# A change to a kernel

A Trainium2 kernel in raw Bass for eight cores. Each change is traced through the code before it is run; then its result is given, and at the end why.

## The kernel

This version passes the check below. Parts that the changes do not touch are left out, as marked.

~~~python
import concourse.bass as bass
from concourse import mybir
from contextlib import ExitStack
import numpy as np
F32 = mybir.dt.float32
BF16 = mybir.dt.bfloat16
ALU = mybir.AluOpType
ACT = mybir.ActivationFunctionType
AXX = mybir.AxisListType.X
B, L, D = 8, 512, 128
H, DK, CH = 4, 32, 32
NCH = L // CH
FIR_S, FIR_L = 5, 64
NS = 16
NT = L // 128
TAPS = 5
NF = L // 2 + 3
NC = NF + 4
NE, HE = 8, 64
PAD = 4
# ... lines 21 to 26 stand in the diff
    p = np.arange(128)
# ... lines 28 to 81 left out
for _name, _v in shape_tables().items():
    TAT[_name] = (_n, _v.shape[1])
    _n += _v.shape[1]
# ... lines 85 to 98 stand in the diff
        n[0] += 1
        ins.then_inc(sem, 1)
        eng.wait_ge(sem, n[0])
    return link
class Mem:
    def __init__(self, nc, ctx):
        sb = lambda n, s, d=F32: ctx.enter_context(nc.sbuf_tensor(n, s, d))
        self.w = sb("weights", [128, WCOLS])
        self.t = sb("tables", [128, TCOLS])
# ... lines 108 to 112 left out
        self.small = sb("small", [128, 128])
# ... lines 114 to 117 left out
        self.xd = sb("x_experts", [128, L])
        self.hd = sb("h_experts", [128, L])
        self.work = sb("work", [128, 76, L])
        self.rows = nc.dram_tensor("scan_rows", (4, 128, 2 * L), F32)
        self.dft = self.work[:, DWORK:DWORK + 5, :].rearrange("p a n -> p (a n)")[:, 0:2 * NT * NF].rearrange("p (a t n) -> p a t n", a=2, t=NT)
        self.fw = self.work[:, DWORK + 5:DWORK + 25, :].rearrange("p (t k) n -> p t k n", t=TAPS)
# ... lines 124 to 131 stand in the diff
    def W(self, name):
        a, n = WAT[name]
        return self.w[:, a:a + n]
    def T(self, name):
        a, n = TAT[name]
        return self.t[:, a:a + n]
    def s(self, i):
        return self.work[:, i, :]
# ... lines 140 to 143 left out
    def __init__(self, m, h):
        self.m, self.h_no, self.L, self.NT = m, h, L // 2, NT // 2
        self.cols = slice(self.L * h, self.L * h + self.L)
        self.ones, self.small, self.sel, self.W, self.T = m.ones, m.small, m.sel, m.W, m.T
        self.xd, self.hd = m.xd[:, self.cols], m.hd[:, self.cols]
        self.ps = [m.ps[4 * h + i % 4][:, 0:self.L] for i in range(8)]
    def s(self, i):
        return self.m.work[:, i, self.cols]
# ... lines 152 to 157 left out
        _, i, p = due.pop(due.index(min(due, key=lambda x: x[:2])))
# ... lines 159 to 161 left out
class Stream:
    def __init__(self, *stages, pace=1.0):
        self.stages, self.pace = stages, pace
        self.engines = [e for e in COMPUTE if any(e in progs for _, (_, progs) in stages)]
    def program(self, engine, eng, sems, met):
        for i, (start, (_, progs)) in enumerate(self.stages):
            if i and engine in self.engines:
# ... lines 169 to 188 stand in the diff
    yield 0
    if loaded:
        pe.wait_ge(m.loads["x"], 16)
# ... lines 192 to 233 left out
    prep, sm = prep_of(m), m.small
    AT = 45
    def vector(v, S):
        yield AT
        link = linker(v, S["chain"])
# ... lines 239 to 264 left out
    def scalar(a, S):
        yield AT + 1
        a.wait_ge(S["sp_in"], 1)
        nc.scalar.activation(sm[:, 90:91], sm[:, 89:90], ACT.Exp).then_inc(S["exps"], 1)
        nc.scalar.activation(sm[:, 93:97], m.W("res"), ACT.Exp, scale=-1.0).then_inc(S["exps"], 1)
        nc.scalar.activation(sm[:, 97:98], m.W("sw"), ACT.Exp, scale=-1.0).then_inc(S["exps"], 1)
        nc.scalar.activation(sm[:, 23:87], m.W("Alog"), ACT.Exp).then_inc(S["exps"], 1)
        a.wait_ge(S["exps"], 4)
        nc.scalar.activation(sm[:, 91:92], sm[:, 90:91], ACT.Ln, bias=sm[:, 122:123]).then_inc(S["exps"], 2)
        a.wait_ge(S["projected"], 1)
        nc.scalar.activation(m.inp_basis[:, :], m.ps[7][:, 0:256], ACT.Copy)
        yield AT + 60
        a.wait_ge(S["decay_rows"], 1)
        nc.scalar.activation(m.a_rep[:, :], m.ps[5][:, 0:64], ACT.Copy)
# ... lines 279 to 288 left out
        rates = sm[:, 23:87].rearrange("p (a g r) -> p a g r", a=4, r=4)
        for b in range(4):
            for r in range(4):
                last = nc.tensor.matmul(m.ps[5][32 * r:32 * r + 32, 16 * b:16 * b + 16], m.T("ident")[:, 32 * b:32 * b + 32], rates[:, :, :, r], start=True, stop=True)
        last.then_inc(S["decay_rows"], 1)
    def gpsimd(g, S):
        yield 0
        g.wait_ge(m.loads["tables"], 16)
        nc.gpsimd.tensor_copy(m.sel[:, 0:8, :].rearrange("p q (r c) -> p (q r) c", c=32), m.T("ident_st").unsqueeze(2).to_broadcast([128, 32, 32]))
        nc.gpsimd.tensor_copy(m.sel[:, 8:16, :].rearrange("p n (e c) -> p (n e) c", e=2), m.T("ident")[:, 0:16].unsqueeze(2).to_broadcast([128, 16, 64]))
# ... lines 299 to 303 left out
AU = 10
# ... lines 305 to 310 stand in the diff
def st_over_chunks(mask):
    return mask.unsqueeze(1).to_broadcast([128, NCH, 32])
def l0_inputs(nc, m, d):
# ... lines 314 to 356 left out
    def vector(v, S):
        yield 0
        link = linker(v, S["chain"])
# ... lines 360 to 387 left out
        nc.vector.transpose(m.s(KT), m.s(KN))
# ... lines 389 to 395 stand in the diff
    GRP = NCH // 2
    gcol = lambda g: slice(256 * g, 256 * g + 256)
# ... lines 398 to 408 left out
    halves = lambda bank: m.ps[bank][:, :].rearrange("p (a t) -> p a t", a=2)
    QK = m.work[:, QN:KB + 1:KB - QN, :]
    R = m.work[:, KBT:KBT + 2, :]
    XR = m.work[:, XR_ST:XR_ST + 2, :]
# ... lines 413 to 419 stand in the diff
        multiplied = [0]
# ... lines 421 to 427 stand in the diff
            if multiplied[0] == PE_TAPS:
# ... lines 429 to 497 left out
    def vector(v, S):
        yield 0
        link = linker(v, S["link"])
# ... lines 501 to 519 left out
            link(nc.vector.tensor_tensor(ch(m.s(XST)[:, gc]), ch(m.s(ZST)[:, gc]), gmask("ident_st"), ALU.add))
# ... lines 521 to 528 left out
                nc.vector.tensor_tensor(ch(m.s(ZST)[:, gc]), ch(m.s(WST)[:, gc]), gmask("ident_st"), ALU.add).then_inc(S["z_plus"], 1)
# ... lines 530 to 552 left out
            nc.vector.scalar_tensor_tensor(ch(m.s(XTST)[:, gc]), ch(m.s(XST)[:, gc]), -1.0, gmask("ident_st"), ALU.mult, ALU.add).then_inc(S["pt"], 1)
# ... lines 554 to 570 left out
        nc.vector.tensor_tensor(m.s(FL), m.s(FL), m.ps[FIR_PS][:, :], ALU.add).then_inc(S["fir_sum"], 1)
# ... lines 572 to 578 stand in the diff
            a.wait_ge(S["nat"], g + 1)
            nc.scalar.activation(m.s(ATT_ST)[:, gcol(g)], halves(GRAM_PS[g])[:, 0, :], ACT.Copy).then_inc(S["att_sb"], 1)
# ... lines 581 to 589 left out
        for g in range(2):
            a.wait_ge(S["pt"], g + 1)
            n0, n1 = GRP * g, min(GRP * g + GRP, NCH - 1)
            nc.scalar.activation(m.s(ST_ALL)[:, 32 * n0 + 32:32 * n1 + 32], halves(KWU_PS[g])[:, 1, 0:32 * (n1 - n0)], ACT.Copy).then_inc(S["ku_sb"], 1)
        for g in range(2):
            a.wait_ge(S["g_st"], g + 1)
# ... lines 596 to 605 stand in the diff
def l0_gate(nc, m):
    vs = m.work[:, VS:VS + 2, :].rearrange("p a n -> p (a n)")[:, 64:64 + L]
    streams = (m.s(SHORT), m.s(FL), m.s(DELTA), vs)
# ... lines 609 to 645 left out
            last = nc.tensor.transpose(m.ps[1][0:16, 128 * t:128 * t + 128], pr[:, 16 * t:16 * t + 16], m.T("ident"))
# ... lines 647 to 657 left out
    def scalar(a, S):
# ... lines 659 to 686 left out
        nc.scalar.activation(m.s(T2), m.s(T2), ACT.Exp, scale=-0.5).then_inc(S["o_rstd"], 1)
    def vector(v, S):
# ... lines 689 to 694 stand in the diff
        nc.vector.tensor_tensor(m.s(ST)[32:48, :], m.ps[2][0:16, :], m.s(M2)[0:16, :], ALU.subtract).then_inc(S["stats"], 1)
# ... lines 696 to 730 left out
    def tensor(pe, S):
        yield 0
        yield from ln_tensor(nc, pe, S, m, m.x[:, :], (0, 1, 2), (0, 1))
        pe.wait_ge(S["h_ready"], 1)
        for i in range(2):
            nc.tensor.matmul(m.ps[2 + i][:, :], m.mixw[:, 2 * i, :], m.h, start=True, stop=False)
            nc.tensor.matmul(m.ps[2 + i][:, :], m.mixw[:, 2 * i + 1, :], m.hp[:, PAD - 1:PAD - 1 + L], start=False, stop=True).then_inc(S["rk"], 1)
        yield 16
        pe.wait_ge(S["k_act"], 1)
        nc.tensor.matmul(m.ps[4][:, :], m.W("Wvf"), m.s(K2), start=True, stop=True).then_inc(S["kv"], 1)
    def scalar(a, S):
        yield 0
        yield from ln_scalar(nc, a, S, m, (0, 1, 2), (0, 1))
        yield 11
        a.wait_ge(S["rk"], 1)
        nc.scalar.activation(m.s(R), m.ps[2][:, :], ACT.Tanh, scale=0.5).then_inc(S["r"], 1)
        a.wait_ge(S["rk"], 2)
        nc.scalar.activation(m.s(K), m.ps[3][:, :], ACT.Relu).then_inc(S["relu"], 1)
    def vector(v, S):
        yield 0
        yield from ln_vector(nc, v, S, m, m.x[:, :], m.h, (0, 1, 2), (0, 1))
        yield 15
        v.wait_ge(S["relu"], 1)
        nc.vector.tensor_tensor(m.s(K2), m.s(K), m.s(K), ALU.mult).then_inc(S["k_act"], 1)
        yield 17
        v.wait_ge(S["kv"], 1)
        v.wait_ge(S["r"], 1)
        nc.vector.scalar_tensor_tensor(m.s(R), m.s(R), 1.0, m.ps[4][:, :], ALU.add, ALU.mult).then_inc(S["rv"], 1)
        v.wait_ge(S["rv"], 1)
        nc.vector.scalar_tensor_tensor(m.x[:, :], m.s(R), 0.5, m.x[:, :], ALU.mult, ALU.add)
    return "ffn", {"tensor": tensor, "vector": vector, "scalar": scalar}
C_PC = 3
C_X1, C_ZS, C_ROWS = 4, 8, 10
C_XT, C_XP, C_T = 18, 20, 23
C_ACC = 33
C_CREP, C_H, C_DBU, C_HC = 0, (4, 5, 31), (22, 75), 23
C_XC = (18, 19, 20, 21)
C_YQ, C_U = 35, 35
YW = NC + 4
# ... lines 770 to 777 stand in the diff
    xt = m.work[:, C_XT:C_XT + 2, :].rearrange("p a n -> p (a n)")
    pc = m.work[:, C_PC, :].bitcast(BF16).rearrange("p (e n) -> p e n", e=2)
    i4 = [(e, k) for e in range(2) for k in range(2)]
    yq, xt4 = channel_spectra(m), xt.rearrange("p (t c) -> p t c", t=NT)
    SPLIT, SKIP = ((28, 29), (27, 30)), 0
    def near(r):
        y = yq[:, 2 * r:2 * r + 2, :]
        return [(m.combos[:, q, 2 * r:2 * r + 2, :], y[:, :, 2 + off:2 + off + NC], y[:, :, 2 - off:2 - off + NC], op)
                for q, (off, op) in enumerate([(o, op) for op in (ALU.add, ALU.subtract) for o in (1, 2)])]
# ... lines 787 to 794 left out
    def tensor(pe, S):
# ... lines 796 to 827 left out
        for i, (e, k) in enumerate(i4):
# ... lines 829 to 834 stand in the diff
        for k in range(2):
# ... lines 836 to 857 left out
        for pair in ((0, 1), (2, 3)):
# ... lines 859 to 867 left out
    def vector(v, S):
        yield 0
        link = linker(v, S["chain"])
# ... lines 871 to 886 left out
        link(nc.vector.memset(yq[:, 2:4, YW - 2:YW], 0.0))
        v.wait_ge(S["spectra"], 4)
# ... lines 889 to 895 stand in the diff
        yield 34
# ... lines 897 to 900 left out
        for i in range(4):
            yield 39 + i
            if i == 2:
                v.wait_ge(S["xd"], 2)
                split(nc.vector, link, 1)
# ... lines 906 to 917 stand in the diff
        nc.gpsimd.memset(yq[:, 0:2, 0:2], 0.0)
        link(nc.gpsimd.memset(yq[:, 0:2, YW - 2:YW], 0.0))
        g.wait_ge(S["spectra"], 2)
# ... lines 921 to 927 stand in the diff
            g.wait_ge(S["skip"], 2 * k + 2)
# ... lines 929 to 941 stand in the diff
# ... lines 942 to 945 left out
# ... lines 946 to 952 stand in the diff
    h_of, dbu_of = (lambda i: hs[i % len(hs)]), (lambda i: dbus[i % len(dbus)])
    da_of = lambda i: m.ps[DA_PS[i % 2]]
    units = ([("conv", o, part) for o in range(4) for part in ("odd", "even")]
             + [("chan", t, 0) for t in range(NT)] + [("time", j, part) for j in range(4) for part in ("odd", "even")])
    CONV, CHAN, TIME = 0, 8, 12
    width = {"conv": NC, "chan": L, "time": HALF}
    bank = lambda i: m.ps[UNIT_PS[i % 2]]
# ... lines 960 to 970 stand in the diff
        odd = b == "odd"
# ... lines 972 to 997 stand in the diff
            spent += cost(x)
            if closes(x):
# ... lines 1000 to 1006 stand in the diff
        for q in range(4 * len(PHASES)):
            k, e = PHASES[q // 4]
            i, b, buf = 2 * e + k, q % 4, q % len(REPS)
            sp.wait_ge(m.moved[f"out{i}"], 16)
            if q < len(REPS):
                if buf >= 2:
                    sp.wait_ge(m.moved[f"out{buf - 2}"], 16)
            else:
                sp.wait_ge(S["dbu"], last_tile(q - len(REPS)) + 1)
                sp.wait_ge(S["da"], last_tile(q - len(REPS)) + 1)
            rows = m.rows[i, 32 * b:32 * b + 32, :].unsqueeze(0).to_broadcast([4, 32, 2 * L])
            pair = REPS[buf]
            sp.dma_start(m.work[:, pair[0]:pair[1] + 1, :].rearrange("p a n -> p (a n)"), rows).then_inc(m.moved[f"in{buf}"], 16)
    def tensor(pe, S):
        yield 0
        def b_rows(g):
            _, e, ng, _ = tile_of(GROUP * g)
            if g >= 2:
                pe.wait_ge(S["dbu"], GROUP * (g - 1))
            nc.tensor.matmul(m.ps[B_PS[g % 2]][:, :], m.sel[0:96, ng, :], pc[0:96, e, :], start=True, stop=True).then_inc(S["b_rows"], 1)
        def c_rows(g):
            _, e, ng, _ = tile_of(GROUP * g)
# ... lines 1029 to 1041 stand in the diff
            g = i // GROUP
# ... lines 1043 to 1045 left out
            for unit, first, end in plan[i]:
# ... lines 1047 to 1049 left out
                for j in range(first, end):
# ... lines 1051 to 1059 stand in the diff
        def c_copy(g):
            a.wait_ge(S["c_rows"], g + 1)
            if g >= 2:
                a.wait_ge(S["hc"], GROUP * (g - 1))
            nc.scalar.activation(m.s(C_CREP + g % 2), m.ps[C_PS][:, :], ACT.Copy).then_inc(S["c_sb"], 1)
# ... lines 1065 to 1071 stand in the diff
                out = m.s(C_TH[p % 2])[:, 0:w]
# ... lines 1073 to 1081 left out
        def finish(i):
            kind, p, _ = units[i]
            th = m.s(C_TH[p % 2])
            if kind == "conv":
                a.wait_ge(S["combined"], p + 1)
                nc.scalar.activation(th, xc(p), ACT.Tanh, bias=m.small[:, 104 + p:105 + p], scale=0.5).then_inc(S["tanh"], 1)
                a.wait_ge(S["tanh"], p + 1)
                nc.scalar.activation(xc(p), xc(p), ACT.Identity, bias=m.W("fftb")[:, p:p + 1]).then_inc(S["gated"], 1)
# ... lines 1090 to 1096 stand in the diff
                if i >= 2:
# ... lines 1098 to 1106 left out
            for unit in ends[i - LEAVE] if i >= LEAVE else []:
# ... lines 1108 to 1117 stand in the diff
            if ng == 0:
                v.wait_ge(*loaded(i))
# ... lines 1120 to 1123 left out
        for i in range(TILE_COUNT):
            if i + 1 < TILE_COUNT:
                dbu(i + 1)
            _, e, _, _ = tile_of(i)
            v.wait_ge(S["dbu"], i + 1)
            v.wait_ge(S["da"], i + 1)
            if i >= len(hs):
# ... lines 1131 to 1141 stand in the diff
        def combine(unit):
            kind, p, _ = units[unit]
            odd, out = m.s(C_TH[p % 2]), xc(p)
# ... lines 1145 to 1150 left out
            nc.gpsimd.tensor_tensor(out[:, 0:HALF], out[:, 0:HALF], odd[:, 0:HALF], plus).then_inc(S["combined"], 1)
        def finish(unit):
# ... lines 1153 to 1160 stand in the diff
                    g.wait_ge(S["summed"], i - 7)
                nc.gpsimd.tensor_tensor(hc(i), h_of(i), m.s(C_CREP + i // GROUP % 2), ALU.mult).then_inc(S["hc"], 1)
            for unit in evens(i - LEAVE, ("conv", "time")):
# ... lines 1164 to 1215 stand in the diff
TILES = 4
# ... lines 1217 to 1219 left out
def l1_route(nc, m):
    NT, L = m.NT, m.L
    tok = m.s(SG)
    lg, mx, eq, m2, pk = tok[:, 0:8 * NT], tok[:, 32:32 + NT], tok[:, 40:40 + 8 * NT], tok[:, 36:36 + NT], tok[:, 128:128 + 32 * NT]
    picked, total = tok[:, 76:76 + NT], tok[:, 80:80 + NT]
# ... lines 1225 to 1243 left out
            last = nc.tensor.transpose(m.ps[6][0:32, 128 * t:128 * t + 128], pk[:, 32 * t:32 * t + 32], m.T("ident"))
# ... lines 1245 to 1275 left out
        link = linker(v, S["chain"])
# ... lines 1277 to 1306 left out
    col = {"a": 0, "b": 1, "g": 2}
    place = {"a": SA, "g": SG}
    bank = lambda i: m.ps[i % TILES]
    HALT_TILE = 5
    outs = [[(w, s) for w in kinds for s in range(3)] for kinds in ("bg", "bag")]
    before = (0, len(outs[0]))
# ... lines 1313 to 1375 left out
        link = linker(v, S["chain"])
        bias = lambda s: m.W("s2b")[:, 1:2] if s == 0 else m.small[:, 125:126]
# ... lines 1378 to 1429 left out
def l1_refine(nc, m, out_dram):
    H0, RES, OUT = HID, HM, HM + 1
    def tensor(pe, S):
        yield 0
        for k in range(2):
            nc.tensor.matmul(m.ps[5 + k][:, :], m.W("r1")[:, 128 * k:128 * k + 128], m.s(INT), start=True, stop=True).then_inc(S["hid"], 1)
        yield 3
        for k in range(2):
            pe.wait_ge(S["gelu"], k + 1)
            last = nc.tensor.matmul(m.ps[7][:, :], m.W("r2")[:, 128 * k:128 * k + 128], m.s(H0 + k), start=(k == 0), stop=(k == 1))
        last.then_inc(S["refined"], 1)
    def scalar(a, S):
        yield 1
        for k in range(2):
            a.wait_ge(S["hid"], k + 1)
            nc.scalar.activation(m.s(H0 + k), m.ps[5 + k][:, :], ACT.Gelu, bias=m.W("r1b")[:, k:k + 1]).then_inc(S["gelu"], 1)
    def vector(v, S):
        yield 0
        nc.vector.tensor_tensor(m.s(RES), m.xd, m.hd, ALU.add).then_inc(S["res"], 1)
        yield 6
        v.wait_ge(S["refined"], 1)
        nc.vector.tensor_scalar(m.s(OUT), m.ps[7][:, :], m.W("r2b"), m.W("iw"), ALU.add, ALU.mult).then_inc(S["scaled"], 1)
        v.wait_ge(S["scaled"], 1)
        v.wait_ge(S["res"], 1)
        nc.vector.tensor_tensor(m.xd, m.s(OUT), m.s(RES), ALU.add).then_inc(S["done"], 1)
    def sync(sp, S):
        yield 8
        sp.wait_ge(S["done"], 1)
        sp.dma_start(out_dram[:, :, m.cols].rearrange("o c t -> (o c) t"), m.xd).then_inc(m.m.stores[m.h_no], 16)
        sp.wait_ge(m.m.stores[m.h_no], 16)
    return f"refine{m.h_no}", {"tensor": tensor, "vector": vector, "scalar": scalar, "sync": sync}
# ... lines 1461 to 1495 stand in the diff
        for name in ("dft", "inverse_dft"):
# ... lines 1497 to 1516 stand in the diff
    A = lambda n: g["L0_attn_" + n]
    F = lambda n: g["L0_ffn_" + n]
    C = lambda n: g["L1_attn_" + n]
    E = lambda n: g["L1_ffn_" + n]
    z = lambda *s: np.zeros(s, np.float32)
    rows = lambda a: np.tile(np.reshape(a, (1, -1)), (128, 1))
# ... lines 1523 to 1583 left out
    fw = C("fft_conv_w").transpose(2, 1, 0)
# ... lines 1585 to 1608 left out
~~~

## The check

Each version is built for the chip and then run in the instruction-level simulator with its race detector on. The run must end, and the outputs must be finite and agree with the reference within bounds. A version can fail by a data race, a semaphore race, a deadlock, NaN or inf, wrong values, a read of memory that it has not written, or a refusal by the build. The simulator fills memory that was never written with NaN and refuses most reads of bytes that still belong to an earlier tile.

## Change 1, to the kernel above

~~~diff
--- before.py
+++ after.py
@@ -21,6 +21,7 @@
 DWORK = 39
 SP_CAP = 40.0
 LAG = 14
+STAGE_SEMS = 34
 GELU_TANH = "gelu_and_others"
 LN_EXP = "natural_log_exp_and_others"
 def shape_tables():
@@ -85,14 +86,25 @@
 TCOLS = _n
 LOADS = ("x", "prep", "taps", "tables", "w_first", "w_rest", "basis", "taps_fft", "edges", "dft", "inverse_dft")
 W_FIRST = WAT["inp"][0]
-REPS = ((6, 7), (73, 74), (10, 11), (12, 13), (14, 15), (16, 17))
+REPS = ((73, 74), (10, 11), (12, 13), (14, 15), (6, 7), (16, 17))
 MOVES = tuple(f"out{i}" for i in range(4)) + tuple(f"in{i}" for i in range(len(REPS)))
+MARKS = ("diag", "delta", "du")
 class Sems(dict):
     def __init__(self, nc, stack, stage):
         self.nc, self.stack, self.stage = nc, stack, stage
     def __missing__(self, name):
         self[name] = self.stack.enter_context(self.nc.semaphore(f"{self.stage}_{name}"))
         return self[name]
+class StageSems(dict):
+    def __init__(self, pool):
+        self.pool = pool
+    def __missing__(self, name):
+        self[name] = self.pool[len(self)]
+        return self[name]
+    def numbers(self):
+        nums = [x.num for x in self.pool]
+        assert sorted(nums) == list(range(min(nums), max(nums) + 1))
+        return range(min(nums), max(nums) + 1)
 def linker(eng, sem):
     n = [0]
     def link(ins):
@@ -124,8 +136,8 @@
         self.combos = self.work[:, DWORK + 25:DWORK + 34, :].rearrange("p a n -> p (a n)")[:, 0:16 * NC].rearrange("p (q k n) -> p q k n", q=4, k=4)
         self.loads = Sems(nc, ctx, "loaded")
         self.stores = Sems(nc, ctx, "stored")
-        self.moved = Sems(nc, ctx, "moved")
-        for names, group in ((LOADS, self.loads), (range(2), self.stores), (MOVES, self.moved)):
+        self.moved, self.marks = Sems(nc, ctx, "moved"), Sems(nc, ctx, "mark")
+        for names, group in ((LOADS, self.loads), (range(2), self.stores), (MOVES, self.moved), (MARKS, self.marks)):
             for name in names:
                 group[name]
         self.ps = [ctx.enter_context(nc.psum_tensor(f"ps{i}", [128, 512], F32)) for i in range(8)]
@@ -169,20 +181,30 @@
                 yield start
                 eng.drain().then_inc(met, 1)
                 eng.wait_ge(met, i * len(self.engines))
+                if isinstance(sems[i - 1], StageSems) and engine == "gpsimd":
+                    eng.sem_clear(sems[i - 1].numbers())
+            elif i and engine in progs:
+                yield start
+                eng.wait_ge(met, i * len(self.engines))
             if engine in progs:
                 for t in progs[engine](eng, sems[i]):
                     yield start + self.pace * t
+def stage_sems(nc, stack, stream, count):
+    if "gpsimd" not in stream.engines or len(stream.stages) == 1:
+        return [Sems(nc, stack, name) for _, (name, _) in stream.stages]
+    pools = [[stack.enter_context(nc.semaphore(f"pool{side}_{i}")) for i in range(count)] for side in range(2)]
+    return [StageSems(pools[i % 2]) for i in range(len(stream.stages))]
 def run_block(nc, *streams):
     streams = [x if isinstance(x, Stream) else Stream((0, x)) for x in streams]
     with ExitStack() as st:
-        sems = [[Sems(nc, st, name) for _, (name, _) in x.stages] for x in streams]
+        sems = [stage_sems(nc, st, x, STAGE_SEMS) for x in streams]
         mets = [st.enter_context(nc.semaphore(f"stage_met_{i}")) for i in range(len(streams))]
         with nc.Block() as block:
             for engine, open_ in (("sync", block.sync), ("tensor", block.tensor), ("vector", block.vector),
                                   ("scalar", block.scalar), ("gpsimd", block.gpsimd)):
                 if any(engine in progs for x in streams for _, (_, progs) in x.stages):
                     open_(lambda eng, engine=engine: emit(eng, [x.program(engine, eng, sems[i], mets[i]) for i, x in enumerate(streams)]))
-        nums = [x.num for group in sems for S in group for x in S.values()] + [x.num for x in mets]
+        nums = [x.num for group in sems for S in group for x in (S.pool if isinstance(S, StageSems) else S.values())] + [x.num for x in mets]
         nc.gpsimd.sem_clear(range(min(nums), max(nums) + 1))
         nc.all_engine_barrier()
 def ln_tensor(nc, pe, S, m, x, scr, banks, loaded=0):
@@ -305,6 +327,8 @@
 XR_ST, WU_ST = 0, 9
 SHORT, DELTA, FL = 8, 5, 14
 DIAG = 20
+def diagonals(m):
+    return m.work[:, DIAG:DIAG + PE_TAPS // 4 + 1, :].rearrange("p a (k c) -> p (a k) c", c=128)
 FIR_BETWEEN = {"gram": 8, "z": 2, "y": 2, "xr": 2, "axr": 2, "wu": 3, "kwu": 3}
 PE_TAPS_BETWEEN = {"z": 2, "y": 2, "xr": 4, "axr": 4, "wu": 4, "kwu": 4}
 PE_TAPS = 3 * (PE_TAPS_BETWEEN["z"] + PE_TAPS_BETWEEN["y"]) + sum(PE_TAPS_BETWEEN[w] for w in ("xr", "axr", "wu", "kwu"))
@@ -389,7 +413,16 @@
         nc.vector.transpose(m.s(KBT), m.s(KB))
         v.wait_ge(m.loads["tables"], 16)
         v.wait_ge(m.loads["w_first"], 16)
-    return "qkv", {"sync": sync, "tensor": tensor, "vector": vector, "scalar": scalar}
+    def gpsimd(g, S):
+        yield 18
+        diag = diagonals(m)
+        g.wait_ge(m.loads["tables"], 16)
+        g.wait_ge(m.loads["w_first"], 16)
+        for first, end in ((0, PE_TAPS // 2), (PE_TAPS // 2, PE_TAPS)):
+            w = m.W("fir_l")[:, FIR_L - PE_TAPS + first:FIR_L - PE_TAPS + end]
+            shape = [128, end - first, 128]
+            nc.gpsimd.tensor_tensor(diag[:, first:end, :], m.T("ident").unsqueeze(1).to_broadcast(shape), w.unsqueeze(2).to_broadcast(shape), ALU.mult).then_inc(m.marks["diag"], 1)
+    return "qkv", {"sync": sync, "tensor": tensor, "vector": vector, "scalar": scalar, "gpsimd": gpsimd}
 def l0_delta(nc, m):
     vp = m.work[:, VS:VS + 2, :].rearrange("p a n -> p (a n)")
     cols = lambda n: slice(32 * n, 32 * n + 32)
@@ -413,7 +446,7 @@
     WU = m.work[:, WU_ST:WU_ST + 2, :]
     low, high = m.T("row_low")[:, 0:1], m.T("row_high")[:, 0:1]
     FIR_PS = 6
-    diag = m.work[:, DIAG:DIAG + PE_TAPS // 4 + 1, :].rearrange("p a (k c) -> p (a k) c", c=128)
+    diag = diagonals(m)
     tap_input = lambda n, k: vp[:, 64 - (n - 1) + k:64 - (n - 1) + k + L]
     def tensor(pe, S):
         yield 0
@@ -421,7 +454,7 @@
         def long_taps(k):
             for j in range(multiplied[0], multiplied[0] + k):
                 if j == 0 or j == PE_TAPS // 2:
-                    pe.wait_ge(S["diag"], 1 + (j > 0))
+                    pe.wait_ge(m.marks["diag"], 1 + (j > 0))
                 last = nc.tensor.matmul(m.ps[FIR_PS][:, :], diag[:, j, :], tap_input(FIR_L, FIR_L - PE_TAPS + j),
                                         start=(j == 0), stop=(j == PE_TAPS - 1))
             multiplied[0] += k
@@ -572,7 +605,7 @@
         v.wait_ge(S["o"], 1)
         v.wait_ge(S["au_sb"], 2)
         link(nc.vector.tensor_tensor(m.s(AU)[:, 32:L], m.s(AU)[:, 32:L], m.ps[GS_PS][:, 32:L], ALU.add))
-        nc.vector.transpose(m.s(DELTA), m.s(AU))
+        nc.vector.transpose(m.s(DELTA), m.s(AU)).then_inc(m.marks["delta"], 1)
     def scalar(a, S):
         yield 0
         for g in range(2):
@@ -596,10 +629,6 @@
             nc.scalar.activation(m.s(AU)[:, gcol(g)], halves(AWU_PS[g])[:, 1, :], ACT.Copy).then_inc(S["au_sb"], 1)
     def gpsimd(g_, S):
         yield 0
-        for first, end in ((0, PE_TAPS // 2), (PE_TAPS // 2, PE_TAPS)):
-            w = m.W("fir_l")[:, FIR_L - PE_TAPS + first:FIR_L - PE_TAPS + end]
-            shape = [128, end - first, 128]
-            nc.gpsimd.tensor_tensor(diag[:, first:end, :], m.T("ident").unsqueeze(1).to_broadcast(shape), w.unsqueeze(2).to_broadcast(shape), ALU.mult).then_inc(S["diag"], 1)
         g_.wait_ge(S["att_sb"], 2)
         nc.gpsimd.tensor_tensor(ch(m.s(ATT_ST)), ch(m.s(ATT_ST)), st_over_chunks(m.T("causal_st")), ALU.mult).then_inc(S["attn"], 1)
     return "delta", {"tensor": tensor, "vector": vector, "scalar": scalar, "gpsimd": gpsimd}
@@ -689,6 +718,7 @@
         yield 0
         link = linker(v, S["chain"])
         nc.vector.memset(m.s(ST), 0.0).then_inc(S["st_zero"], 1)
+        yield 13
         v.wait_ge(S["st_zero"], 1)
         v.wait_ge(S["mean_sq"], 1)
         v.wait_ge(S["stats"], 3)
@@ -770,8 +800,20 @@
 def channel_spectra(m):
     return m.work[:, C_YQ:C_YQ + 3, :].rearrange("p a n -> p (a n)")[:, 0:4 * YW].rearrange("p (k n) -> p k n", k=4)
 C_TH = (2, 32)
+ROW_ORDER = [2 * e + k for k in range(2) for e in range(2)]
+def load_rows(sp, m, q):
+    i, b, buf = ROW_ORDER[q // 4], q % 4, q % len(REPS)
+    pair = m.work[:, REPS[buf][0]:REPS[buf][1] + 1, :].rearrange("p a n -> p (a n)")
+    for r in range(4):
+        sp.dma_start(pair[32 * r:32 * r + 32, :], m.rows[i, 32 * b:32 * b + 32, :]).then_inc(m.moved[f"in{buf}"], 16)
 delta_of = lambda m, i: m.s(C_ROWS + 2 * i)
 du_of = lambda m, i: m.s(C_ROWS + 2 * i + 1)
+CONV_Q = {"odd": ((3, 4), (0, 1, 2)), "even": ((0, 1, 2), (3, 4))}
+UNIT_PS = (6, 7)
+def conv_products(m, o, part):
+    yq, col = channel_spectra(m), slice(128 * o, 128 * o + 128)
+    near = lambda q, k: m.combos[:, q - 1, k, :] if q else yq[:, k, 2:2 + NC]
+    return [(m.fw[:, (2, 1, 0, 3, 4)[q], k, col], near(q, k)) for k in range(4) for q in CONV_Q[part][k // 2]]
 def l1_inputs(nc, m):
     XZ_PS, XT_PS, XDBL_PS, DT_PS, DFT_PS = (2, 3, 4, 0), (1, 2), (3, 1), (2, 4, 0, 3), (5, 6, 7, 5)
     xp = m.work[:, C_XP:C_XP + 3, :].rearrange("p a n -> p (a n)")[:, 0:2 * (L + 8)].rearrange("p (k n) -> p k n", k=2)
@@ -829,6 +871,16 @@
             pe.wait_ge(S["xd"], e + 1)
             nc.tensor.matmul(m.ps[DT_PS[i]][:, :], m.W("dtproj")[:, 256 * e + 128 * k:256 * e + 128 * k + 128], m.s(C_T + 8 + e),
                              start=True, stop=True).then_inc(S["dt"], 1)
+        yield 40
+        pe.wait_ge(S["spectra"], 4)
+        for part, bank in zip(("odd", "even"), UNIT_PS):
+            ps = conv_products(m, 0, part)
+            for j, (w, y) in enumerate(ps):
+                if part == "odd" and j == 0:
+                    pe.wait_ge(S["near0"], 4)
+                if part == "odd" and j == 4:
+                    pe.wait_ge(S["near1"], 4)
+                nc.tensor.matmul(m.ps[bank][:, 0:NC], w, y, start=(j == 0), stop=(j == len(ps) - 1))
     def scalar(a, S):
         yield 0
         yield from ln_scalar(nc, a, S, m, (0, 1, 2), (0, 1))
@@ -889,7 +941,7 @@
         y = yq[:, 2:4, :]
         link(nc.vector.tensor_scalar(y[:, :, 2 + NF:6 + NF], y[:, :, 6:2:-1], -1.0, None, ALU.mult))
         for out, a, b, op in near(1):
-            nc.vector.tensor_tensor(out, a, b, op)
+            nc.vector.tensor_tensor(out, a, b, op).then_inc(S["near1"], 1)
         v.wait_ge(S["xz_used"], 4)
         for k in range(2):
             link(nc.vector.tensor_reduce(m.small[:, 100 + k:101 + k], m.s(C_ZS + k), AXX, ALU.max))
@@ -906,12 +958,25 @@
             v.wait_ge(S["sp_ln"], i + 1)
             nc.vector.scalar_tensor_tensor(delta_of(m, i), m.ps[DT_PS[i]][:, :], m.W("dtb")[:, i:i + 1], m.s(C_T + i), ALU.add, ALU.max).then_inc(S["delta"], 1)
             v.wait_ge(S["delta"], i + 1)
-            nc.vector.tensor_tensor(du_of(m, i), delta_of(m, i), m.s(C_X1 + i), ALU.mult).then_inc(S["du"], 1)
+            nc.vector.tensor_tensor(du_of(m, i), delta_of(m, i), m.s(C_X1 + i), ALU.mult).then_inc(m.marks["du"], 1)
     def sync(sp, S):
-        for i in range(4):
-            yield 40 + i
-            sp.wait_ge(S["du"], i + 1)
+        def store(i):
+            sp.wait_ge(m.marks["du"], i + 1)
             sp.dma_start(m.rows[i, :, :].rearrange("p (a n) -> p a n", a=2), m.work[:, C_ROWS + 2 * i:C_ROWS + 2 * i + 2, :]).then_inc(m.moved[f"out{i}"], 16)
+        yield 40
+        store(0)
+        store(1)
+        sp.wait_ge(m.moved["out0"], 16)
+        load_rows(sp, m, 0)
+        load_rows(sp, m, 1)
+        yield 42
+        store(2)
+        sp.wait_ge(m.moved["out1"], 16)
+        load_rows(sp, m, 2)
+        yield 43
+        store(3)
+        sp.wait_ge(m.moved["out2"], 16)
+        load_rows(sp, m, 3)
     def gpsimd(g, S):
         yield 0
         link = linker(g, S["pool_chain"])
@@ -921,7 +986,7 @@
         y = yq[:, 0:2, :]
         link(nc.gpsimd.tensor_copy(y[:, :, 2 + NF:6 + NF], y[:, :, 6:2:-1]))
         for out, a, b, op in near(0):
-            nc.gpsimd.tensor_tensor(out, a, b, op)
+            nc.gpsimd.tensor_tensor(out, a, b, op).then_inc(S["near0"], 1)
         g.wait_ge(S["xd"], 1)
         split(nc.gpsimd, link, 0)
         for k in range(2):
@@ -929,13 +994,12 @@
             nc.gpsimd.tensor_tensor(m.s(C_ACC + k), m.s(C_ACC + k), m.s(SKIP + k), ALU.add)
     return "proj", {"sync": sync, "tensor": tensor, "vector": vector, "scalar": scalar, "gpsimd": gpsimd}
 def l1_core(nc, m):
-    yq = channel_spectra(m)
     pc = m.work[:, C_PC, :].bitcast(BF16).rearrange("p (e n) -> p e n", e=2)
     u = m.work[:, C_U:C_U + 4, :]
     xc = lambda o: m.s(C_XC[o])
     sq = xc
     HALF = L // 2 + 1
-    DA_PS, B_PS, C_PS, SUM_PS, UNIT_PS = (0, 1), (2, 3), 4, 5, (6, 7)
+    DA_PS, B_PS, C_PS, SUM_PS, OUT_PS = (0, 1), (2, 3), 4, 5, 6
     TILE_COUNT, GROUP = 64, 4
     GROUPS = TILE_COUNT // GROUP
     PHASES = [(k, e) for k in range(2) for e in range(2)]
@@ -946,7 +1010,7 @@
     rep_no = lambda i: 4 * (i // 16) + i % 4
     last_tile = lambda q: 16 * (q // 4) + 12 + q % 4
     pair_of = lambda i: REPS[rep_no(i) % len(REPS)]
-    loaded = lambda i: (m.moved[f"in{rep_no(i) % len(REPS)}"], 16 * (rep_no(i) // len(REPS) + 1))
+    loaded = lambda i: (m.moved[f"in{rep_no(i) % len(REPS)}"], 64 * (rep_no(i) // len(REPS) + 1))
     hs = (m.s(C_H[0]), m.s(C_H[1]), m.s(C_H[2]), m.xd[:, :])
     dbus = (m.s(C_DBU[0]), m.s(C_DBU[1]), m.hd[:, :])
     hc = lambda i: m.s(C_HC + i % 8)
@@ -960,11 +1024,7 @@
     def products(i):
         kind, a, b = units[i]
         if kind == "conv":
-            col = slice(128 * a, 128 * a + 128)
-            near = lambda q, k: m.combos[:, q - 1, k, :] if q else yq[:, k, 2:2 + NC]
-            sums, diffs = (0, 1, 2), (3, 4)
-            qs = (diffs, sums) if b == "odd" else (sums, diffs)
-            return [(m.fw[:, (2, 1, 0, 3, 4)[q], k, col], near(q, k)) for k in range(4) for q in qs[k // 2]]
+            return conv_products(m, a, b)
         if kind == "chan":
             return [(xc(k)[:, 128 * a:128 * a + 128], m.inv[:, k, :]) for k in range(4)]
         c, r = a // 2, a % 2
@@ -972,26 +1032,27 @@
         col = 128 * c + 256 * (r != odd)
         return [(u[:, t, col:col + 128], m.dft[:, int(odd), t, 0:HALF]) for t in range(NT)]
     cut = lambda unit, size: [(unit, j, min(j + size, len(products(unit)))) for j in range(0, len(products(unit)), size)]
-    order = [(CONV, 0, 4), (CONV + 1, 0, 6), (CONV, 4, 10), (CONV + 1, 6, 10)]
-    order += [x for i in range(CONV + 2, CHAN) for x in cut(i, 5)]
+    EARLY = 2
+    order = [x for i in range(CONV + EARLY, CHAN) for x in cut(i, 5)]
     order += [(CHAN, 0, 2), (CHAN + 1, 0, 2), (CHAN, 2, 3), (CHAN + 1, 2, 3), (CHAN, 3, 4), (CHAN + 1, 3, 4)]
     order += [x for i in range(CHAN + 2, len(units)) for x in cut(i, 2)]
     closes = lambda x: x[2] == len(products(x[0]))
     LEAVE, FINISH = 1, 3
     def operands(unit, first, end):
         kind = units[unit][0]
-        free = [("unit_out", unit - 1, unit - 2, LEAVE + 1)] if unit >= 2 and first == 0 else []
+        free = [("unit_out", unit - 1, unit - 2, LEAVE + 1)] if first == 0 else []
         if kind == "chan":
             return free + [("xc", end, 2 * end - 1, FINISH + 3)]
         if kind == "time":
             return free + [("unit_out", CHAN + end, CHAN + end - 1, LEAVE + 2)]
         return free
     cost = lambda x: (x[2] - x[1]) * width[units[x[0]][0]]
-    total, spent, ended, todo = sum(map(cost, order)), 0, {}, list(order)
+    total, spent, ended, todo = sum(map(cost, order)), 0, {u_: -1 for u_ in range(EARLY)}, list(order)
+    SPECTRAL_END = 52
     plan = []
     for i in range(TILE_COUNT):
         plan.append([])
-        share = total * min(1, (i + 1) / (TILE_COUNT - 8))
+        share = total * min(1, (i + 1) / SPECTRAL_END)
         while todo and spent + cost(todo[0]) / 2 <= share and all(ended.get(u_, i) + lag <= i for _, _, u_, lag in operands(*todo[0])):
             x = todo.pop(0)
             plan[-1].append(x)
@@ -1000,7 +1061,16 @@
                 ended[x[0]] = i
     assert not todo, (todo, plan[-1])
     LAST = TILE_COUNT + FINISH
-    ends = [[x[0] for x in p if closes(x)] for p in plan] + [[] for _ in range(LAST)]
+    ends = [[u_ for u_ in range(len(units)) if ended[u_] == i] for i in range(TILE_COUNT)] + [[] for _ in range(LAST)]
+    ends[0] = list(range(EARLY)) + ends[0]
+    squared = [ended[TIME + 4 * k + 3] + FINISH for k in range(2)]
+    POWER, MAG, STATS, RSTD, RATE, OUT, PROJ = (1, 2, 3, 4, 5, 6, 7)
+    step = lambda what, k: squared[k] + what
+    assert step(PROJ, 1) < TILE_COUNT, squared
+    HALF_SUM = TILE_COUNT // 2 + 6
+    sm = m.small
+    area = m.s(DWORK + 33)[:, 256:400]
+    stat = lambda what, k: area[:, 8 * what + k:8 * what + k + 1]
     evens = lambda i, kinds: [x for x in ends[i] if i >= 0 and units[x][0] in kinds and units[x][2] == "even"] if i >= 0 else []
     def sync(sp, S):
         yield 0
@@ -1029,13 +1099,22 @@
             if g:
                 pe.wait_ge(S["c_sb"], g)
             nc.tensor.matmul(m.ps[C_PS][:, :], m.sel[0:96, 4 + ng, :], pc[0:96, e, :], start=True, stop=True).then_inc(S["c_rows"], 1)
+        def skip(k):
+            if k:
+                pe.wait_ge(S["y"], 1)
+            nc.tensor.matmul(m.ps[SUM_PS][:, :], m.T("ident"), m.s(C_ACC + k), start=True, stop=False)
+        def project(k, what, first=False, last=False):
+            return nc.tensor.matmul(m.ps[OUT_PS][:, :], m.W("outp")[:, 128 * k:128 * k + 128], what, start=first, stop=last)
         def add(g):
-            if g == GROUPS // 2:
-                pe.wait_ge(S["half_summed"], 1)
+            if g in (0, GROUPS // 2):
+                skip(int(g > 0))
             for i in range(GROUP * g, GROUP * g + GROUP):
-                pe.wait_ge(S["hc"], i + 1)
+                if i < TILE_COUNT - 1:
+                    pe.wait_ge(S["hc"], i + 1)
+                else:
+                    pe.wait_ge(S["hc_last"], 1)
                 q = slice(32 * (i % 4), 32 * (i % 4) + 32)
-                nc.tensor.matmul(m.ps[SUM_PS][q, :], m.T("ident_st"), hc(i), start=(i % 32 < 4), stop=(i % 32 >= 28)).then_inc(S["summed"], 1)
+                nc.tensor.matmul(m.ps[SUM_PS][q, :], m.T("ident_st"), hc(i), start=False, stop=(i % 32 >= 28)).then_inc(S["summed"], 1)
         b_rows(0)
         c_rows(0)
         for i in range(TILE_COUNT):
@@ -1051,9 +1130,20 @@
                     last = nc.tensor.matmul(bank(unit)[:, 0:width[units[unit][0]]], ps[j][0], ps[j][1], start=(j == 0), stop=(j == len(ps) - 1))
                 if end == len(ps):
                     last.then_inc(S["unit"], 1)
+            for k in range(2):
+                if i == step(PROJ, k):
+                    if k == 0:
+                        pe.wait_ge(S["unit_out"], len(units))
+                    pe.wait_ge(S["branch"], k + 1)
+                    project(k, sq(2 * k), first=(k == 0))
+                    if k:
+                        pe.wait_ge(S["y"], 1)
+                        project(0, m.s(C_ACC))
             if i % GROUP == 2 and g:
                 add(g - 1)
         add(GROUPS - 1)
+        pe.wait_ge(S["y"], 2)
+        project(1, m.s(C_ACC + 1), last=True).then_inc(S["proj"], 1)
     def scalar(a, S):
         yield 0
         a.wait_ge(S["halves"], 1)
@@ -1065,7 +1155,8 @@
         def leave(i):
             kind, p, b = units[i]
             w = width[kind]
-            a.wait_ge(S["unit"], i + 1)
+            if i >= EARLY:
+                a.wait_ge(S["unit"], i + 1 - EARLY)
             if kind == "chan":
                 out = u[:, p, :]
             elif b == "odd":
@@ -1090,7 +1181,22 @@
                 nc.scalar.activation(th, th, ACT.Identity, bias=m.small[:, 108:109], scale=0.5).then_inc(S["gated"], 1)
             else:
                 a.wait_ge(S["combined"], 4 + p + 1)
-                nc.scalar.activation(sq(p), sq(p), ACT.Square)
+                nc.scalar.activation(sq(p), sq(p), ACT.Square).then_inc(S["squares"], 1)
+        def magnitude(k):
+            if k == 0:
+                nc.scalar.preload_act_table_set(LN_EXP)
+            a.wait_ge(S["power"], k + 1)
+            nc.scalar.activation(sq(2 * k), sq(2 * k), ACT.Ln, bias=m.small[:, 109:110]).then_inc(S["mag_log"], 1)
+            a.wait_ge(S["mag_log"], k + 1)
+            nc.scalar.activation(sq(2 * k), sq(2 * k), ACT.Exp, scale=0.5).then_inc(S["mag"], 1)
+        def rstd(k):
+            a.wait_ge(S["stats"], k + 1)
+            nc.scalar.activation(stat(2, k), stat(1, k), ACT.Ln, bias=m.small[:, 120:121], scale=sm[:, 116 + k:117 + k]).then_inc(S["std_log"], 1)
+            a.wait_ge(S["std_log"], k + 1)
+            nc.scalar.activation(stat(3, k), stat(2, k), ACT.Exp, scale=-0.5).then_inc(S["rstd"], 1)
+        def branch(k):
+            a.wait_ge(S["rates"], k + 1)
+            nc.scalar.activation(sq(2 * k), sq(2 * k), ACT.Identity, bias=stat(6, k), scale=stat(4, k)).then_inc(S["branch"], 1)
         for i in range(LAST):
             if i < TILE_COUNT:
                 k, e, ng, b = tile_of(i)
@@ -1108,10 +1214,20 @@
                 leave(unit)
             for unit in evens(i - FINISH, ("conv", "time")):
                 finish(unit)
+            for k in range(2):
+                for what, do in ((MAG, magnitude), (RSTD, rstd), (OUT, branch)):
+                    if i == step(what, k):
+                        do(k)
     def vector(v, S):
         yield 0
-        nc.vector.tensor_scalar(m.small[:, 104:108], m.W("fftb"), 0.5, None, ALU.mult)
-        nc.vector.memset(m.small[:, 108:109], 0.5).then_inc(S["halves"], 1)
+        nc.vector.tensor_scalar(sm[:, 104:108], m.W("fftb"), 0.5, None, ALU.mult)
+        nc.vector.memset(sm[:, 109:110], 1e-30)
+        nc.vector.memset(sm[:, 108:109], 0.5).then_inc(S["halves"], 1)
+        link = linker(v, S["chain"])
+        link(nc.vector.tensor_scalar(sm[:, 102:104], sm[:, 100:102], -1.0, None, ALU.mult))
+        nc.vector.tensor_tensor(sm[:, 114:116], sm[:, 100:102], sm[:, 102:104], ALU.max)
+        nc.vector.tensor_tensor(sm[:, 118:120], sm[:, 100:102], sm[:, 102:104], ALU.min)
+        nc.vector.tensor_tensor(sm[:, 116:118], sm[:, 100:102], sm[:, 100:102], ALU.mult).then_inc(S["peaks"], 1)
         def dbu(i):
             _, _, ng, _ = tile_of(i)
             v.wait_ge(S["b_rows"], i // GROUP + 1)
@@ -1131,11 +1247,24 @@
                 v.wait_ge(S["hc"], i - len(hs) + 1)
             s = slice(None) if e == 0 else slice(None, None, -1)
             nc.vector.tensor_tensor_scan(h_of(i)[:, s], da_of(i)[:, s], dbu_of(i)[:, s], 0.0, ALU.mult, ALU.add).then_inc(S["h"], 1)
-            if i == TILE_COUNT // 2 + 6:
+            if i == HALF_SUM:
                 v.wait_ge(S["summed"], TILE_COUNT // 2)
-                nc.vector.tensor_tensor(m.s(C_ACC), m.s(C_ACC), m.ps[SUM_PS][:, :], ALU.add).then_inc(S["half_summed"], 1)
+                nc.vector.tensor_tensor(m.s(C_ACC), m.s(C_ZS), m.ps[SUM_PS][:, :], ALU.mult).then_inc(S["y"], 1)
+            for k in range(2):
+                if i == step(STATS, k):
+                    v.wait_ge(S["mag"], k + 1)
+                    nc.vector.bn_stats(area[:, 64 + 8 * k:70 + 8 * k], sq(2 * k)).then_inc(S["bn"], 1)
+                    v.wait_ge(S["bn"], k + 1)
+                    nc.vector.bn_aggr(area[:, k:k + 9:8], area[:, 64 + 8 * k:70 + 8 * k]).then_inc(S["stats"], 1)
+        last = TILE_COUNT - 1
+        v.wait_ge(S["h"], last + 1)
+        v.wait_ge(S["c_sb"], GROUPS)
+        v.wait_ge(S["summed"], last - 7)
+        nc.vector.tensor_tensor(hc(last), h_of(last), m.s(C_CREP + (GROUPS - 1) % 2), ALU.mult).then_inc(S["hc_last"], 1)
         v.wait_ge(S["summed"], TILE_COUNT)
-        nc.vector.tensor_tensor(m.s(C_ACC + 1), m.s(C_ACC + 1), m.ps[SUM_PS][:, :], ALU.add)
+        nc.vector.tensor_tensor(m.s(C_ACC + 1), m.s(C_ZS + 1), m.ps[SUM_PS][:, :], ALU.mult).then_inc(S["y"], 1)
+        v.wait_ge(S["proj"], 1)
+        nc.vector.tensor_tensor(m.xd[:, :], m.x[:, :], m.ps[OUT_PS][:, :], ALU.add)
     def gpsimd(g, S):
         yield 0
         link = linker(g, S["pool_chain"])
@@ -1153,8 +1282,17 @@
             _, p, _ = units[unit]
             g.wait_ge(S["gated"], 2 * p + 2)
             nc.gpsimd.tensor_tensor(xc(p), xc(p), m.s(C_TH[p % 2]), ALU.mult).then_inc(S["xc"], 1)
+        def power(k):
+            g.wait_ge(S["squares"], 2 * k + 2)
+            nc.gpsimd.tensor_tensor(sq(2 * k), sq(2 * k), sq(2 * k + 1), ALU.add).then_inc(S["power"], 1)
+        def rates(k):
+            g.wait_ge(S["rstd"], k + 1)
+            nc.gpsimd.tensor_tensor(stat(4, k), stat(3, k), sm[:, 114 + k:115 + k], ALU.mult)
+            link(nc.gpsimd.tensor_tensor(stat(5, k), stat(3, k), sm[:, 118 + k:119 + k], ALU.mult))
+            nc.gpsimd.tensor_tensor(stat(6, k), stat(5, k), stat(0, k), ALU.mult).then_inc(S["rates"], 1)
+        g.wait_ge(S["peaks"], 1)
         for i in range(LAST):
-            if i < TILE_COUNT:
+            if i < TILE_COUNT - 1:
                 g.wait_ge(S["h"], i + 1)
                 g.wait_ge(S["c_sb"], i // GROUP + 1)
                 if i >= 8:
@@ -1164,52 +1302,12 @@
                 combine(unit)
             for unit in evens(i - FINISH, ("conv",)):
                 finish(unit)
+            for k in range(2):
+                if i == step(POWER, k):
+                    power(k)
+                if i == step(RATE, k):
+                    rates(k)
     return "scan", {"sync": sync, "tensor": tensor, "vector": vector, "scalar": scalar, "gpsimd": gpsimd}
-def l1_output(nc, m):
-    sq = lambda i: m.s(C_XC[i])
-    sm = m.small
-    def vector(v, S):
-        yield 0
-        link = linker(v, S["chain"])
-        for k in range(2):
-            nc.vector.tensor_tensor(sq(2 * k), sq(2 * k), sq(2 * k + 1), ALU.add).then_inc(S["power"], 1)
-        for k in range(2):
-            link(nc.vector.tensor_tensor(m.s(C_ACC + k), m.s(C_ACC + k), m.s(C_ZS + k), ALU.mult))
-        link(nc.vector.tensor_scalar(sm[:, 102:104], sm[:, 100:102], -1.0, None, ALU.mult))
-        link(nc.vector.tensor_tensor(sm[:, 100:102], sm[:, 100:102], sm[:, 102:104], ALU.max))
-        for k in range(2):
-            v.wait_ge(S["mag"], k + 1)
-            link(nc.vector.bn_stats(m.s(0)[:, 0:6], sq(2 * k)))
-            link(nc.vector.bn_aggr(m.s(0)[:, 8 + 2 * k:10 + 2 * k], m.s(0)[:, 0:6]))
-            z, mean, var = sm[:, 100 + k:101 + k], m.s(0)[:, 8 + 2 * k:9 + 2 * k], m.s(0)[:, 9 + 2 * k:10 + 2 * k]
-            link(nc.vector.tensor_tensor(var, var, z, ALU.mult))
-            link(nc.vector.tensor_tensor(var, var, z, ALU.mult))
-            nc.vector.tensor_scalar(m.s(0)[:, 16 + k:17 + k], var, 1e-5, None, ALU.add).then_inc(S["var"], 1)
-        for k in range(2):
-            v.wait_ge(S["std"], k + 1)
-            z, mean = sm[:, 100 + k:101 + k], m.s(0)[:, 8 + 2 * k:9 + 2 * k]
-            r = m.s(0)[:, 20 + k:21 + k]
-            link(nc.vector.reciprocal(r, m.s(0)[:, 18 + k:19 + k]))
-            link(nc.vector.tensor_tensor(r, r, z, ALU.mult))
-            link(nc.vector.tensor_scalar(sq(2 * k), sq(2 * k), mean, r, ALU.subtract, ALU.mult))
-            nc.vector.tensor_tensor(m.s(C_ACC + k), m.s(C_ACC + k), sq(2 * k), ALU.add).then_inc(S["y"], 1)
-        v.wait_ge(S["proj"], 1)
-        nc.vector.tensor_tensor(m.xd[:, :], m.x[:, :], m.ps[0][:, :], ALU.add)
-    def scalar(a, S):
-        yield 0
-        for k in range(2):
-            a.wait_ge(S["power"], k + 1)
-            nc.scalar.activation(sq(2 * k), sq(2 * k), ACT.Sqrt).then_inc(S["mag"], 1)
-        for k in range(2):
-            a.wait_ge(S["var"], k + 1)
-            nc.scalar.activation(m.s(0)[:, 18 + k:19 + k], m.s(0)[:, 16 + k:17 + k], ACT.Sqrt).then_inc(S["std"], 1)
-    def tensor(pe, S):
-        yield 0
-        for k in range(2):
-            pe.wait_ge(S["y"], k + 1)
-            last = nc.tensor.matmul(m.ps[0][:, :], m.W("outp")[:, 128 * k:128 * k + 128], m.s(C_ACC + k), start=(k == 0), stop=(k == 1))
-        last.then_inc(S["proj"], 1)
-    return "mout", {"tensor": tensor, "vector": vector, "scalar": scalar}
 MASK, WGT, RF, HID, HM = DWORK, DWORK + 4, DWORK + 6, DWORK + 7, DWORK + 12
 INT, VEL, HALT = DWORK + 16, DWORK + 17, DWORK + 18
 SG, SA, SPT, XM, ACCV, TA = DWORK + 19, DWORK + 22, DWORK + 25, DWORK + 28, DWORK + 29, DWORK + 30
@@ -1461,35 +1559,36 @@
 def fold_weights(nc, m, d):
     rows = lambda r: m.fw[:, :, r, :]
     RE_LOW, IM_HIGH, IM_LOW, RE_HIGH = range(4)
-    AT = 60
+    AT = 144
     tap = lambda t: m.fw[:, t, :, :]
     TAP_PAIRS = ((1, 3), (0, 4))
     def gpsimd(g, S):
         yield AT
         g.wait_ge(m.loads["taps_fft"], 16)
+        g.wait_ge(m.marks["delta"], 1)
         nc.gpsimd.tensor_tensor(rows(RE_HIGH), rows(RE_LOW), rows(RE_HIGH), ALU.subtract).then_inc(S["differences"], 1)
         nc.gpsimd.tensor_tensor(rows(IM_HIGH), rows(IM_HIGH), rows(IM_LOW), ALU.subtract).then_inc(S["differences"], 1)
-        yield AT + 15
+        yield AT + 9
         g.wait_ge(m.loads["edges"], 32)
         g.wait_ge(S["sums"], 2)
         for lo, hi in TAP_PAIRS:
             nc.gpsimd.tensor_tensor(tap(hi), tap(hi), tap(lo), ALU.subtract).then_inc(S["tap_differences"], 1)
     def vector(v, S):
         for i, (low, high, op) in enumerate(((RE_LOW, RE_HIGH, ALU.subtract), (IM_LOW, IM_HIGH, ALU.add))):
-            yield AT + 12 + 7 * i
+            yield AT + 5 * i
             v.wait_ge(S["differences"], i + 1)
             nc.vector.scalar_tensor_tensor(rows(low), rows(low), 2.0, rows(high), ALU.mult, op).then_inc(S["sums"], 1)
         for i, (lo, hi) in enumerate(TAP_PAIRS):
-            yield AT + 33 + 7 * i
+            yield AT + 16 + 5 * i
             v.wait_ge(S["tap_differences"], i + 1)
             nc.vector.scalar_tensor_tensor(tap(lo), tap(lo), 2.0, tap(hi), ALU.mult, ALU.add)
     def scalar(a, S):
-        yield AT + 26
+        yield AT + 25
         a.wait_ge(S["sums"], 2)
         a.wait_ge(m.loads["edges"], 32)
         nc.scalar.activation(tap(2), tap(2), ACT.Copy, scale=2.0)
     def sync(sp, S):
-        yield AT + 15
+        yield AT + 9
         sp.wait_ge(S["sums"], 2)
         for i, r in enumerate((RE_HIGH, IM_HIGH)):
             sp.dma_start(m.fw[0:1, :, r, :], d["edge"][i:i + 1, :].rearrange("o (t n) -> o t n", t=TAPS)).then_inc(m.loads["edges"], 16)
@@ -1497,20 +1596,16 @@
             sp.wait_ge(m.loads[name], 16)
     return "fold", {"sync": sync, "gpsimd": gpsimd, "vector": vector, "scalar": scalar}
 def build(nc, d, out):
-    AT = (38, 142, 195, 215)
+    AT = (38, 142, 195, 215, 270)
     with ExitStack() as ctx:
         m = Mem(nc, ctx)
         def mixing_stages():
             return Stream((0, l0_inputs(nc, m, d)), (AT[0], l0_delta(nc, m)), (AT[1], l0_gate(nc, m)),
-                          (AT[2], l0_ffn(nc, m)), (AT[3], l1_inputs(nc, m)))
-        def scan_stages():
-            run_block(nc, l1_core(nc, m))
-            run_block(nc, l1_output(nc, m))
+                          (AT[2], l0_ffn(nc, m)), (AT[3], l1_inputs(nc, m)), (AT[4], l1_core(nc, m)))
         def expert_stages(h, start):
             v = Half(m, h)
             return Stream((start, l1_route(nc, v)), (start + 34, l1_steps(nc, v)), (start + 80, l1_refine(nc, v, out)))
         run_block(nc, mixing_stages(), constants(nc, m), fold_weights(nc, m, d))
-        scan_stages()
         run_block(nc, expert_stages(0, 0), expert_stages(1, LAG))
 def lay_out(inputs, np):
     g = {k: np.asarray(v) for k, v in inputs.items()}
~~~

### Trace

1. The hunks in order.
   - `STAGE_SEMS = 34` is added.
   - `REPS` becomes `((73,74),(10,11),(12,13),(14,15),(6,7),(16,17))`. `MARKS` and `StageSems` are added.
   - `m.marks` is created.
   - `program` makes gpsimd clear the previous stage's pool, and gives a non-compute engine a wait on `met`. `stage_sems` builds two pools of 34.
   - `diagonals(m)` is factored out. Its writes (`work` rows from 20) move from delta to qkv on gpsimd, and the signal moves to `m.marks["diag"]`.
   - The last transpose of delta increments `m.marks["delta"]`. The gate vector program gets `yield 13`.
   - `load_rows` writes REPS 0..3 with four DMAs each on `in{buf}`. `conv_products` is shared.
   - The proj tensor program computes conv units 0 and 1 into banks 6 and 7. `near0` and `near1` are new, and `du` moves to marks.
   - The proj sync program issues `load_rows` for q = 0..3.
   - In `l1_core`, `loaded` goes from 16 to 64 per generation. The order, ends, power, magnitude, stats, rates, skip, projection and last-tile steps are added. `l1_output` is removed.
   - `fold_weights` moves to 144 and waits on the delta mark. `build` makes the scan a sixth stage at 270.

2. Pool clearing. For stage i every engine in `self.engines` does `drain().then_inc(met, 1)` and waits `i * len(self.engines)`. Then gpsimd does `eng.sem_clear(sems[i - 1].numbers())`. Could stage i+1, which shares the pool of i-1, start before the clear? Its entry needs gpsimd's next drain increment, which comes after the clear in gpsimd's stream. Sync does not drain, but the proj sync program waits only on `m.marks` and `m.moved`, which are never cleared there. The qkv sync body is left out. The order of clears holds on the printed lines.

3. Pool size. Names in scan seen in print: b_rows, c_rows, c_sb, hc, hc_last, summed, unit, unit_out, y, proj, branch, halves, tanh, gated, combined, xc, squares, power, mag_log, mag, stats, std_log, rstd, rates, bn, h, da, dbu, chain, peaks, pool_chain. That is 31, under 34. Delta's names are partly left out, so its count cannot be formed.

4. Diagonals. PE_TAPS = 3*(2+2) + 4*4 = 28, so rows 20..26 are written by gpsimd at 18 in qkv. It waits for `tables` and `w_first`. The tensor engine waits `marks["diag"]` 1, then 2 at tap 14. Whether qkv scratch uses rows 20..26 is in left-out lines.

5. Fold at 144. Gpsimd waits `marks["delta"]`, set in delta, which it has already left through the met at 142. Vector at 144 and 149 waits differences from gpsimd at 144. Gpsimd and sync at 153 wait `sums` 2 from vector at 149. Vector at 160 waits `tap_differences` from 153. Every producer has an earlier time, so no cycle appears.

6. Early convolution. Units 0 and 1 leave without a wait on `unit` (`if i >= EARLY`), and later units wait `i + 1 - EARLY`. The matmuls of units 0 and 1 are in proj, whose tensor drain precedes scan's scalar. Unit 2, the first `conv` in the order, gets `free` from unit 0 through `ended = -1`. These counts agree.

7. Preload in proj sync. `store(0)`, `store(1)`, then wait `out0` 16. `load_rows(0)` writes rows 73,74 and `load_rows(1)` writes rows 10,11, which were delta and du of 0 and are stored by then. After `out1`, q=2 writes 12,13. After `out2`, q=3 writes 14,15. `ROW_ORDER` is [0,2,1,3], so q = 0..3 all read `m.rows[0]`. Each adds 4*16 = 64 to in0..in3. This part is consistent with `loaded`'s 64.

8. Does the scan sync program then begin at q = 4 and issue in 64s? The hunk at old line 1000 covers 1000..1006 and ends at `def sync(sp, S): yield 0`. The next hunk starts at old 1029 / new 1099. The offset is 70 on both sides (1007 → 1077, 1029 → 1099), so the lines between are unchanged: `for q in range(4 * len(PHASES))`, and one broadcast `sp.dma_start(...).then_inc(m.moved[f"in{buf}"], 16)`.

9. First trips of that loop in the new version. q=0: i=0, buf=0, wait `out0` ≥ 16, already true. `buf >= 2` is false. A DMA writes rows 73,74 again and adds 16 to in0. Nothing here waits for in0's 64 or for any reader.

10. Who touches rows 73,74 at that time? Vector's `dbu(0)` does `v.wait_ge(*loaded(0))`, that is in0 ≥ 64, which the proj preload alone meets, and then works from that pair. The scan sync DMA of q=0 is issued as soon as sync has passed met 20 and `out0`. No wait puts it before or after the read. It is also a second write to bytes that the `load_rows` DMAs write. The Trainium skill, on two DMAs through the same engine, states that an earlier one need not have finished writing, and that only the completion semaphore orders them. The bytes carry the same values, but this write and the read are unordered.

11. The same kind of wait has a mixed count on in2 and in3. Either can reach 64 with three of the four preload completions plus the 16 of the scan DMA, so the ≥ 64 no longer proves that all preloads landed. In practice the preload is probably long done by then.

12. Further on. Tile 16: `rep_no` = 4, buf 4, `loaded` = (in4, 64). in4 receives 16 from q=4 and 16 from q=10, 32 in total. The wait for 64 can never be met. q=6 in turn needs `dbu` of `last_tile(0) + 1` = 13, which is reached. So the scan stops at the tile-16 load on every schedule, even if the races pass.

13. Remaining places. `skip(k)` starts bank 5 over 128 partitions with `start=True`, then quadrant matmuls use start=False, so they accumulate. `skip(1)` waits y 1, after the vector read. `project` uses bank 6 after `unit_out` reaches `len(units)`. GpSimd's new operands are all SBUF. `area` is row 72 columns 256..399, and combos end at 4208 - 4096 = 112 in row 72, so they are disjoint.

14. Weighing. The scan's unchanged sync loop rewrites buffers that proj has filled and that tiles 0.. read, from the first trip. That unordered access is met at scan start. The starved wait on in4 is certain but comes at tile 16. A semaphore-race report on in2 or in3 is a neighbour of the same fault. The forecast is that the race detector stops on the doubled load of rows 73,74 (or 10,11) first, with the hang standing behind it.

Verdict before the run: it fails with a data race (chance of passing: 2 in 100).

### Result

The version failed with a data race.

~~~text
RaceCondition: Single-core race (core 0)
WRITE(work) without proper synchronization with prior op READ(work) which is Activation instruction #89, but this WRITE is only synchronized with Activation instructions through #88. The current op is SDMA packets on HWDGE queue of SP (qSPDynamicHW) engines 0,1,2,3 (#32 on engine 0).
Prior Instruction I-2775 : ACT Activation wait:S[moved_in0]>=64 out=[dt.float32@ps0_set:[[512, 128], [1, 512]]] in=[dt.float32@work_set+37376:[[38912, 128], [1, 512]], 0, dt.float32@decay_rates_set:[[64, 128], [1, 1]], 0] func=ActivationFunctionType.Exp  update:S[pool1_1]++1
Current Instruction I-97 :  SP DMACopy wait:S[moved_out0]>=16 out=[dt.float32@work_set+37376:[[38912, 128], [1, 1], [1, 1024]]] in=[dt.float32@scan_rows_set:[[0, 4], [1024, 32], [1, 1024]]] queue=qSPDynamicHW mode=Copy oob_is_err=True cce_op=AluOpType.bypass single_packet=False ant_dge_precooked=False  update:S[moved_in0]+=16
~~~

## Trying a fix

Steps 8 to 10 found this: I-97 is the scan loop's q=0 broadcast, waiting only on moved_out0, into row 37376/512 = 73. The prior reader is ScalarE's Exp I-2775, not VectorE. The loop must start at q=4 and, for step 12, add 64 per load.

~~~diff
--- before.py
+++ after.py
@@ -1075,5 +1075,5 @@
     def sync(sp, S):
         yield 0
-        for q in range(4 * len(PHASES)):
+        for q in range(4, 4 * len(PHASES)):
             k, e = PHASES[q // 4]
             i, b, buf = 2 * e + k, q % 4, q % len(REPS)
@@ -1085,7 +1085,5 @@
                 sp.wait_ge(S["dbu"], last_tile(q - len(REPS)) + 1)
                 sp.wait_ge(S["da"], last_tile(q - len(REPS)) + 1)
-            rows = m.rows[i, 32 * b:32 * b + 32, :].unsqueeze(0).to_broadcast([4, 32, 2 * L])
-            pair = REPS[buf]
-            sp.dma_start(m.work[:, pair[0]:pair[1] + 1, :].rearrange("p a n -> p (a n)"), rows).then_inc(m.moved[f"in{buf}"], 16)
+            load_rows(sp, m, q)
     def tensor(pe, S):
         yield 0
~~~

Loads 0 to 3 are now issued once, in proj, and each later load_rows adds the 64 that loaded counts. Load 4 into rows 6 and 7 follows the stage meeting; load 5 waits for out3 before rewriting rows 16 and 17; later ones wait for dbu and da. The remaining risk is a second fault in the reordered scan, fold or projection that the first race hid. Chance of passing: 84 in 100.

The patched version passed the check.

The passing run confirms that starting the loop at `range(4, 4 * len(PHASES))` and calling `load_rows(sp, m, q)` together clear the race and leave no later hang; neither line was tested alone, and the patched version was not run on a chip. It cures the fault and keeps the early loads. It gives up the single broadcast DMA for four per load. Left over: `buf >= 2` is now always true where tested, and `b` is unused.

## Why change 1 failed

The rule is from the message and the code: a write must be ordered after every earlier read of its bytes. A wait that the early load alone satisfies gives no order between its reader and a second load of the same pair.

Before the change the scan loop was the only loader. Each reader waited for that loop's own DMA, and the later rounds waited for `S["dbu"]` and `S["da"]` before they rewrote a pair.

On a chip the raced bytes are rewritten with the same values, so that collision alone should change little. The same stale loop still adds only 16 on in4, where tile 16 waits for 64, so the chip run would hang (not run).

The trace in hindsight. The forecast was right, by the real cause. Steps 7 to 10 decided it. Step 10 named Vector's `dbu(0)` as the reader; the message names the Activation `Exp`, another reader that waits for the same load.

Step 12 is false in "16 from q=10, 32 in total": q=10 waits for `dbu` ≥ `last_tile(4) + 1` = 29, never reached once tile 16 stalls, so in4 stays at 16. The hang still follows, and the patched version lacks it. It also lacks step 11's mixed count.

Step 5 is false in "Every producer has an earlier time": vector at 144 waits for gpsimd at 144, and gpsimd at 153 waits for the `edges` loads of sync at 153. The patched version keeps these times and ran to its end.

Steps 3 (delta's names) and 4 (qkv scratch) rested on left-out lines. The patched version leaves both as they were, so its pass settles them: a stage with more than 34 names would run past the end of its pool in `StageSems.__missing__` during the build, and no race or wrong value came from the diagonals.

To carry over. When loads move to an earlier stage, check that the old loading loop skips them, or orders each repeat after the readers of the early load, and that it adds the count that readers now expect. A reader satisfied by the early load no longer orders a repeated one.
